# A change to a kernel

A Trainium2 kernel in Tile for eight cores. Each change is traced through the code before it is run; then its result is given, and at the end why.

## The inputs

From the reference program:

~~~python
kernel_name = 'mk_adaln_ffn_d1_seqx_r4_3d3f42'
~~~

The reference program's inputs, by name, type and shape, before any split over the cores:

~~~text
x: bfloat16 [64, 64, 256]
cond_256: bfloat16 [64, 64]
L0_cond_rms_w: bfloat16 [256]
L0_cond_wg_W: bfloat16 [256, 8]
L0_cond_wg_b: bfloat16 [8]
L0_cond_gg_W: bfloat16 [64, 8]
L0_cond_gg_b: bfloat16 [8]
L0_cond_W1: bfloat16 [8, 256, 512]
L0_cond_b1: bfloat16 [8, 512]
L0_cond_W2: bfloat16 [8, 512, 512]
L0_cond_b2: bfloat16 [8, 512]
L0_cond_W3: bfloat16 [8, 512, 256]
L0_cond_b3: bfloat16 [8, 256]
L0_ffn_weight: bfloat16 [256, 256]
L0_ffn_bias: bfloat16 [256]
~~~

## The kernel

This version passes the check below.

~~~python
from concourse import bass, mybir
from concourse.libnrt import PhysicalAddress, get_dma_mask_from_physical, logical_to_physical_core_id
F32 = mybir.dt.float32
BF16 = mybir.dt.bfloat16
FP16 = mybir.dt.float16
U32 = mybir.dt.uint32
I32 = mybir.dt.int32
ACT = mybir.ActivationFunctionType
OP = mybir.AluOpType
AX = mybir.AxisListType
ENG = mybir.EngineType
GROUPS = [list(range(8))]
MAGIC = 1536.0
CAP = 256
LIMIT = 256
def input_shard_spec():
    ax = ("core_a", "core_b", "hbm")
    return {"x": (ax, None, None), "cond_256": (ax, None)}
def kernel(tc, ins, outs):
    nc = tc.nc
    out = outs[0]
    x, cond = ins["x"], ins["cond_256"]
    E = 8
    V, S, T, G, D = nc.vector, nc.scalar, nc.tensor, nc.gpsimd, nc.sync
    with (
        tc.sbuf_pool(name="const", bufs=1) as const,
        tc.sbuf_pool(name="wts", bufs=8) as wts,
        tc.sbuf_pool(name="act", bufs=2) as actp,
        tc.psum_pool(name="pacc", bufs=1) as pacc,
        tc.psum_pool(name="ps", bufs=6) as ps,
    ):
        def ptile(shape, dt, name):
            return ps.tile(shape, dt, name=name, tag="ps")
        xk = const.tile([128, 4, 256], BF16, name="xk")
        wg = const.tile([128, 2, 8], BF16, name="wg")
        rw = const.tile([128, 2], BF16, name="rw")
        condb = const.tile([8, 64], BF16, name="condb")
        gg = const.tile([66, 8], BF16, name="gg")
        b12 = const.tile([16, 512], BF16, name="b12")
        b3b = const.tile([8, 256], BF16, name="b3b")
        fw = const.tile([128, 2, 256], BF16, name="fw")
        fb = const.tile([128, 256], BF16, name="fb")
        W1s = [wts.tile([128, 2, 512], BF16, name="w1") for _ in range(E)]
        W2s = [wts.tile([128, 4, 512], BF16, name="w2") for _ in range(E)]
        W3s = [wts.tile([128, 4, 256], BF16, name="w3") for _ in range(E)]
        def load_expert(e):
            D.dma_start(out=W1s[e][:], in_=ins["L0_cond_W1"][e].rearrange("(p c) m -> p c m", c=2))
            D.dma_start(out=W2s[e][:], in_=ins["L0_cond_W2"][e].rearrange("(p c) m -> p c m", c=4))
            D.dma_start(out=W3s[e][:], in_=ins["L0_cond_W3"][e].rearrange("(p c) m -> p c m", c=4))
        with tc.manual_schedule(engines={ENG.SP}):
            D.dma_start(out=xk[:], in_=x[:, :, :].rearrange("b s h -> (b s) h").rearrange("(p t) h -> p t h", t=4))
            D.dma_start(out=wg[:], in_=ins["L0_cond_wg_W"][:, :].rearrange("(p c) e -> p c e", c=2))
            D.dma_start(out=rw[:], in_=ins["L0_cond_rms_w"][:].rearrange("(p c) -> p c", c=2))
            D.dma_start(out=condb[:], in_=cond[:, :])
            D.dma_start(out=gg[0:64, :], in_=ins["L0_cond_gg_W"][:, :])
            D.dma_start(out=b12[0:8, :], in_=ins["L0_cond_b1"][:, :])
            D.dma_start(out=b12[8:16, :], in_=ins["L0_cond_b2"][:, :])
            load_expert(0)
            D.dma_start(out=b3b[:], in_=ins["L0_cond_b3"][:, :])
            for e in range(1, E):
                load_expert(e)
                if e == 2:
                    D.dma_start(out=fw[:], in_=ins["L0_ffn_weight"][:, :].rearrange("(c p) k -> p c k", p=128))
                    D.dma_start(out=fb[:], in_=ins["L0_ffn_bias"][:].unsqueeze(0).broadcast_to([128, 256]))
        ident = const.tile([128, 128], BF16, name="ident")
        tri = const.tile([128, 128], BF16, name="tri")
        onesb = const.tile([128, 128], BF16, name="onesb")
        ones128 = const.tile([128, 128], F32, name="ones128")
        iot8 = const.tile([128, 4, 8], F32, name="iot8")
        iota512 = const.tile([128, 512], FP16, name="iota512")
        R = const.tile([128, 4, 8, 2], FP16, name="R")
        h2s = [const.tile([128, 4, CAP], BF16, name=f"h2_{i}") for i in range(2)]
        ys = [const.tile([128, 2, 256], BF16, name=f"y_{i}") for i in range(2)]
        eps = const.tile([128, 1], F32, name="eps")
        condT = const.tile([66, 8, 16], BF16, name="condT")
        identf = const.tile([128, 128], F32, name="identf")
        xb = const.tile([128, 4, 256], F32, name="xb")
        one1 = const.tile([1, 1], I32, name="one1")
        magic = const.tile([128, 1], F32, name="magic")
        negm = const.tile([1, 128], FP16, name="negm")
        pwarm = ptile([128, 128], F32, "pwarm")
        def warm(n):
            for _ in range(n):
                T.matmul(pwarm[:], lhsT=onesb[:], rhs=onesb[:], start=True, stop=True, skip_group_check=True)
        with tc.manual_schedule(engines={ENG.Pool, ENG.DVE, ENG.Activation, ENG.PE}):
            S.preload_act_table_set("natural_log_exp_and_others")
            G.memset(ident[:], 0.0)
            G.affine_select(out=ident[:], in_=ident[:], compare_op=OP.not_equal, fill=1.0, base=0,
                            pattern=[[-1, 128]], channel_multiplier=1)
            G.dma_start(out=gg[64:65, :], in_=ins["L0_cond_gg_b"][:].unsqueeze(0))
            G.dma_start(out=gg[65:66, :], in_=ins["L0_cond_wg_b"][:].unsqueeze(0))
            G.memset(tri[:], 0.0)
            G.affine_select(out=tri[:], in_=tri[:], compare_op=OP.is_ge, fill=1.0, base=0,
                            pattern=[[-1, 128]], channel_multiplier=1)
            G.iota(iot8[:], pattern=[[0, 4], [1, 8]], base=0, channel_multiplier=0, allow_small_or_imprecise_dtypes=True)
            G.iota(iota512[:], pattern=[[1, 512]], base=1, channel_multiplier=0, allow_small_or_imprecise_dtypes=True)
            G.iota(R[:, :, :, 0], pattern=[[128, 4], [0, 8]], base=1, channel_multiplier=1, allow_small_or_imprecise_dtypes=True)
            V.memset(onesb[:], 1.0)
            V.memset(one1[:], 1)
            V.memset(eps[:], 1e-6)
            V.memset(magic[:], MAGIC)
            V.memset(negm[:], -MAGIC)
            V.memset(condT[64:66, :, :], 1.0)
            warm(22)
            for t_ in h2s + ys:
                V.memset(t_[:], 0.0)
            V.memset(ones128[:], 1.0)
            V.tensor_scalar(identf[:], ident[:], 1.0 / 127.0, None, op0=OP.mult)
            ssq = const.tile([128, 4], F32, name="ssq")
            junk = const.tile([128, 256], F32, name="junk")
            for t in range(4):
                S.activation(junk[:], xk[:, t, :], ACT.Square, accum_out=ssq[:, t:t + 1])
            pts = [ptile([128, 512], BF16, "pst") for _ in range(2)]
            for c in range(2):
                for t in range(4):
                    T.transpose(pts[c][:, t * 128:(t + 1) * 128], xk[:, t, c::2], ident[:])
            pc = ptile([64, 8], BF16, "pc")
            warm(2)
            wgf = const.tile([128, 2, 8], F32, name="wgf")
            wghl = const.tile([128, 2, 16], BF16, name="wghl")
            V.tensor_tensor(wgf[:], wg[:], rw[:].unsqueeze(2).broadcast_to([128, 2, 8]), op=OP.mult)
            V.tensor_copy(wghl[:, :, 0:8], wgf[:])
            V.tensor_tensor(wghl[:, :, 8:16], wgf[:], wghl[:, :, 0:8], op=OP.subtract)
            xT = const.tile([128, 2, 512], BF16, name="xT")
            for c in range(2):
                V.tensor_copy(xT[:, c, :], pts[c][:])
            rstd = const.tile([128, 4], F32, name="rstd")
            S.activation(rstd[:], ssq[:], ACT.Ln, bias=eps[:], scale=1.0 / 256.0)
            S.activation(rstd[:], rstd[:], ACT.Exp, scale=-0.5)
            pl = ptile([128, 4, 8], F32, "pl")
            for c in range(2):
                for t in range(4):
                    for h in range(2):
                        T.matmul(pl[:, t, :], lhsT=xT[:, c, t * 128:(t + 1) * 128], rhs=wghl[:, c, h * 8:h * 8 + 8],
                                 start=(t == 0 and c == 0 and h == 0), stop=(c == 1 and h == 1), skip_group_check=True)
                if c == 0:
                    warm(1)
                    T.transpose(pc[:], condb[:], ident[0:8, 0:8])
                    V.tensor_copy(condT[0:64, :, :], pc[:].unsqueeze(2).broadcast_to([64, 8, 16]))
            warm(2)
            pg = ptile([128, 8], F32, "pg")
            T.matmul(pg[:], lhsT=condT[:].rearrange("p a b -> p (a b)"), rhs=gg[:], start=True, stop=True)
            gen = const.tile([128, 8], F32, name="gen")
            S.copy(gen[:], pg[:])
            warm(2)
            pbb = ptile([128, 4, 16], BF16, "pbb")
            for c in range(4):
                T.transpose(pbb[:, c, :], b12[:, c::4], ident[0:16, 0:16])
            bb = const.tile([128, 4, 16], F32, name="bb")
            S.copy(bb[:], pbb[:])
            warm(21)
            lg = const.tile([128, 4, 8], F32, name="lg")
            V.tensor_tensor(lg[:], pl[:], rstd[:].unsqueeze(2).broadcast_to([128, 4, 8]), op=OP.mult)
            V.tensor_tensor(lg[:], lg[:], gen[:].unsqueeze(1).broadcast_to([128, 4, 8]), op=OP.add)
            top = const.tile([128, 4, 8], F32, name="top")
            topi = const.tile([128, 4, 8], U32, name="topi")
            for t in range(4):
                V.max(top[:, t, :], lg[:, t, :])
            for t in range(4):
                V.max_index(topi[:, t, :], top[:, t, :], lg[:, t, :])
            topf = const.tile([128, 4, 2], F32, name="topf")
            V.tensor_copy(topf[:], topi[:, :, 0:2])
            m0 = const.tile([128, 4, 8], F32, name="m0")
            m1 = const.tile([128, 4, 8], F32, name="m1")
            V.tensor_tensor(m0[:], iot8[:], topf[:, :, 0:1].broadcast_to([128, 4, 8]), op=OP.is_equal)
            V.tensor_tensor(m1[:], iot8[:], topf[:, :, 1:2].broadcast_to([128, 4, 8]), op=OP.is_equal)
            M = const.tile([128, 4, 8], BF16, name="M")
            V.tensor_tensor(M[:], m0[:], m1[:], op=OP.add)
            pp = ptile([128, 5, 8], F32, "pp")
            T.matmul(pp[:, 0:4, :], lhsT=tri[:], rhs=M[:], start=True, stop=False, skip_group_check=True)
            for k in range(4):
                nb = 4 - k
                T.matmul(pp[:, k + 1:5, :], lhsT=onesb[:], rhs=M[:, k:k + 1, :].broadcast_to([128, nb, 8]),
                         start=False, stop=(k == 3), skip_group_check=True)
            ex = const.tile([128, 4, 8], F32, name="ex")
            V.tensor_tensor(ex[:], top[:], top[:, :, 0:1].broadcast_to([128, 4, 8]), op=OP.subtract)
            S.activation(ex[:], ex[:], ACT.Exp)
            cnt = const.tile([1, 33], I32, name="cnt")
            late = const.tile([128, 4, 8], BF16, name="late")
            gt = const.tile([1, 8], F32, name="gt")
            V.tensor_scalar(cnt[:, 0:8], pp[0:1, 4, :], 1.0, float(CAP), op0=OP.max, op1=OP.min)
            posm = const.tile([128, 4, 8], F32, name="posm")
            V.scalar_tensor_tensor(posm[:], pp[:, 0:4, :], 1.0, M[:], op0=OP.add, op1=OP.mult)
            V.tensor_scalar(late[:], pp[:, 0:4, :], 128.0, None, op0=OP.is_ge)
            warm(8)
            pn = ptile([1, 8], F32, "pn")
            for tt in range(4):
                T.matmul(pn[:], lhsT=onesb[:, 0:1], rhs=late[:, tt, :], start=(tt == 0), stop=(tt == 3))
        why = "counts of a 0/1 mask over 512 tokens, clamped above"
        _, (one_v,) = nc.values_load_multi_w_load_instructions(
            one1[0:1, 0:1], engines=[ENG.PE, ENG.Activation, ENG.DVE], min_val=1, max_val=1,
            skip_runtime_bounds_check_because="a constant")
        def shapes(eng, vals, base, mk):
            regs = [eng.shape_register(base + e) for e in range(E)]
            for h in range(2):
                eng.move_shape(regs[4 * h:4 * h + 4], [mk(v) for v in vals[4 * h:4 * h + 4]])
            return regs
        one = lambda v: [(1, v), (1, one_v), (1, one_v), (1, one_v)]
        back = lambda v: [(-1, v), (1, one_v), (1, one_v), (1, one_v)]
        two = lambda v: [(1, v), (CAP, 2), (1, one_v), (1, one_v)]
        pct = ptile([8, 512], BF16, "pct")
        cwT = const.tile([8, 512], BF16, name="cwT")
        cT = [pacc.tile([128, 512], F32, name=f"cT{hc}") for hc in range(2)]
        P = [None] * E
        xg = [None] * E
        gs = [None] * E
        pt_ = [None] * E
        tws = [None] * E
        def gen_P(e, *tts):
            if not tts or tts[0] == 0:
                P[e] = actp.tile([128, 4, CAP], BF16, name="P", bufs=3)
            for tt in tts or range(4):
                V.tensor_scalar(P[e][:, tt, :], iota512[:, 0:CAP], posm[:, tt, e:e + 1], None, op0=OP.is_equal)
        def gather(e):
            g = gs[e] = ptile([128, 2, CAP], F32, "g")
            for hc in range(2):
                for tt in range(4):
                    T.matmul(g[:, hc, :].shape_from_register(peA[e]), lhsT=xk[:, tt, hc::2],
                             rhs=P[e][:, tt, :].shape_from_register(peA[e]), start=(tt == 0), stop=(tt == 3))
        def gather_evac(e):
            g = gs[e]
            xg[e] = actp.tile([128, 2, CAP], BF16, name="xg")
            if e == 0:
                S.activation(xg[e][:, 0, :].shape_from_register(acA[e]), g[:, 0, :].shape_from_register(acA[e]), ACT.Copy)
                V.tensor_copy(xg[e][:, 1, :].shape_from_register(dvA[e]), g[:, 1, :].shape_from_register(dvA[e]))
            else:
                S.activation(xg[e][:].shape_from_register(acG[e]), g[:].shape_from_register(acG[e]), ACT.Copy)
        def tokw(e):
            tw = ptile([128, 2, 2], F32, "tw")
            for j in range(2):
                for tt in range(4):
                    T.matmul(tw[:, j, :], lhsT=P[e][:, tt, j * 128:(j + 1) * 128], rhs=R[:, tt, e, :],
                             start=(tt == 0), stop=(tt == 3))
            tws[e] = actp.tile([128, 2, 2], F32, name="tws")
            V.tensor_copy(tws[e][:], tw[:])
        def gen_PT(e):
            pt_[e] = actp.tile([128, 2, 512], BF16, name="ptw", bufs=3)
            V.tensor_scalar(pt_[e][:, 0, :], iota512[:], tws[e][:, 0, 0:1], tws[e][:, 0, 1:2], op0=OP.is_equal, op1=OP.mult)
            V.tensor_scalar(pt_[e][:, 1, ::-1].shape_from_register(dvC[e]), iota512[:, ::-1].shape_from_register(dvC[e]),
                            tws[e][:, 1, 0:1], tws[e][:, 1, 1:2], op0=OP.is_equal, op1=OP.mult)
        def evac_relu(e, dst, src, bias, m):
            if m % 2 == 0:
                S.activation(dst.shape_from_register(acA[e]), src.shape_from_register(acA[e]), ACT.Relu, bias=bias)
            else:
                V.tensor_scalar(dst.shape_from_register(dvA[e]), src.shape_from_register(dvA[e]), bias, 0.0, op0=OP.add, op1=OP.max)
        def l1(e, mid=None):
            h1 = actp.tile([128, 4, CAP], BF16, name="h1")
            for m in range(4):
                p1 = ptile([128, CAP], F32, "p1")
                for c in range(2):
                    T.matmul(p1[:].shape_from_register(peA[e]), lhsT=W1s[e][:, c, m::4],
                             rhs=xg[e][:, c, :].shape_from_register(peA[e]), start=(c == 0), stop=(c == 1))
                evac_relu(e, h1[:, m, :], p1[:], bb[:, m, e:e + 1], m)
                if mid and m == 1:
                    mid()
            return h1
        def l2(e, h1):
            h2 = h2s[e % 2]
            for m in range(4):
                p2 = ptile([128, CAP], F32, "p2")
                for c in range(4):
                    T.matmul(p2[:].shape_from_register(peA[e]), lhsT=W2s[e][:, c, m::4],
                             rhs=h1[:, c, :].shape_from_register(peA[e]), start=(c == 0), stop=(c == 3))
                evac_relu(e, h2[:, m, :], p2[:], bb[:, m, 8 + e:9 + e], m)
            return h2
        def l3(e, h2):
            y = ys[e % 2]
            for j in range(2):
                py = ptile([128, 256], F32, "py")
                for c in range(4):
                    o_, r_ = py[:], W3s[e][:, c, :]
                    if j:
                        o_, r_ = o_.shape_from_register(peL[e]), r_.shape_from_register(peL[e])
                    T.matmul(o_, lhsT=h2[:, c, j * 128:(j + 1) * 128], rhs=r_, start=(c == 0), stop=(c == 3))
                if j:
                    V.tensor_copy(y[:, j, :].shape_from_register(dvL[e]), py[:].shape_from_register(dvL[e]))
                else:
                    S.copy(y[:, j, :], py[:])
        def l3_last(e, h2):
            y = ys[e % 2]
            for hc in range(2):
                cs = slice(hc * 128, hc * 128 + 128)
                for j in range(2):
                    py = ptile([128, 128], F32, "py")
                    for c in range(4):
                        T.matmul(py[:], lhsT=h2[:, c, j * 128:(j + 1) * 128], rhs=W3s[e][:, c, cs], start=(c == 0), stop=(c == 3))
                    (V.tensor_copy if j else S.copy)(y[:, j, cs], py[:])
        def combine_half(e, hc):
            y = ys[e % 2]
            for j in range(2):
                o_ = cT[hc][:, ::-1] if j else cT[hc][:]
                reg = (peC1 if j else peC0)[e]
                T.matmul(o_.shape_from_register(reg), lhsT=y[:, j, hc * 128:(hc + 1) * 128],
                         rhs=(pt_[e][:, j, ::-1] if j else pt_[e][:, j, :]).shape_from_register(reg), start=False,
                         stop=(e == E - 1 and j == 1), skip_group_check=True)
        def combine(e):
            for hc in range(2):
                combine_half(e, hc)
        fabs = const.tile([128, 2], F32, name="fabs")
        wsc = const.tile([128, 1], F32, name="wsc")
        thr = const.tile([128, 2], F32, name="thr")
        qpos = const.tile([128, 2, 256], BF16, name="qpos")
        qw = const.tile([128, 2, 256], BF16, name="qw")
        qwT = const.tile([128, 2, 256], FP16, name="qwT")
        csum = const.tile([1, 256], FP16, name="csum")
        ones16 = const.tile([128, 1], FP16, name="ones16")
        def ffn_w(e):
            if e == 1:
                V.memset(ones16[:], 1.0)
            if e in (1, 2):
                V.tensor_reduce(fabs[:, e - 1:e], fw[:, e - 1, :], AX.X, OP.add, apply_absolute_value=True)
            if e == 3:
                pw = ptile([128, 2], F32, "pw")
                T.matmul(pw[:], lhsT=ones128[:], rhs=fabs[:], start=True, stop=True)
                V.tensor_reduce(wsc[:], pw[:], AX.X, OP.add)
                V.tensor_scalar(wsc[:], wsc[:], 1.0 / 65536.0, None, op0=OP.mult)
                V.tensor_scalar(thr[:, 0:1], wsc[:], 0.5, None, op0=OP.mult)
                V.tensor_scalar(thr[:, 1:2], wsc[:], -0.5, None, op0=OP.mult)
                V.tensor_scalar(qpos[:], fw[:], thr[:, 1:2], None, op0=OP.is_lt)
            if e in (4, 5):
                V.scalar_tensor_tensor(qw[:, e - 4, :], fw[:, e - 4, :], thr[:, 0:1], qpos[:, e - 4, :], op0=OP.is_gt, op1=OP.subtract)
            if e == 6:
                for c in range(2):
                    pq = ptile([128, 256], BF16, "pq")
                    for oc in range(2):
                        T.transpose(pq[:, oc * 128:(oc + 1) * 128], qw[:, oc, c * 128:(c + 1) * 128], ident[:])
                    S.copy(qwT[:, c, :], pq[:])
            if e == 7:
                pcs = ptile([1, 256], F32, "pcs")
                for c in range(2):
                    T.matmul(pcs[:], lhsT=ones16[:], rhs=qwT[:, c, :], start=(c == 0), stop=(c == 1))
                S.copy(csum[:], pcs[:])
        am = const.tile([128, 2], F32, name="am")
        Po = const.tile([128, 4, 256], BF16, name="Po")
        xo = const.tile([128, 2, 256], BF16, name="xo")
        two_ = const.tile([128, 2, 2], F32, name="two_")
        pto = const.tile([128, 2, 512], BF16, name="pto")
        ho = [const.tile([128, 4, 256], BF16, name=f"ho{i}") for i in range(2)]
        yo = const.tile([128, 2, 256], BF16, name="yo")
        W1o = const.tile([128, 2, 512], BF16, name="W1o")
        W2o = const.tile([128, 4, 512], BF16, name="W2o")
        W3o = const.tile([128, 4, 256], BF16, name="W3o")
        pose = const.tile([128, 4], F32, name="pose")
        Re = const.tile([128, 4, 2], FP16, name="Re")
        be = const.tile([128, 4, 2], F32, name="be")
        def overflow_expert(e, pf):
            es = bass.ds(e, 1)
            D.dma_start(out=W1o[:], in_=ins["L0_cond_W1"][es].rearrange("a (p c) m -> p (a c) m", c=2))
            D.dma_start(out=W2o[:], in_=ins["L0_cond_W2"][es].rearrange("a (p c) m -> p (a c) m", c=4))
            D.dma_start(out=W3o[:], in_=ins["L0_cond_W3"][es].rearrange("a (p c) m -> p (a c) m", c=4))
            V.tensor_copy(pose[:], posm[:, :, es].rearrange("p t a -> p (t a)"))
            V.tensor_copy(Re[:], R[:, :, es, :].rearrange("p t a k -> p t (a k)"))
            V.tensor_copy(be[:, :, 0:1], bb[:, :, bass.ds(e, 1)])
            V.tensor_copy(be[:, :, 1:2], bb[:, :, bass.ds(e + 8, 1)])
            for tt in range(4):
                V.tensor_scalar(Po[:, tt, :], iota512[:, 256:512], pose[:, tt:tt + 1], None, op0=OP.is_equal)
            for hc in range(2):
                for tt in range(4):
                    T.matmul(pf[:, hc, :], lhsT=xk[:, tt, hc::2], rhs=Po[:, tt, :], start=(tt == 0), stop=(tt == 3), skip_group_check=True)
            S.copy(xo[:], pf[:])
            for j in range(2):
                for tt in range(4):
                    T.matmul(pf[:, j, 0:2], lhsT=Po[:, tt, j * 128:(j + 1) * 128], rhs=Re[:, tt, :],
                             start=(tt == 0), stop=(tt == 3), skip_group_check=True)
            V.tensor_copy(two_[:], pf[:, :, 0:2])
            for j in range(2):
                V.tensor_scalar(pto[:, j, :], iota512[:], two_[:, j, 0:1], two_[:, j, 1:2], op0=OP.is_equal, op1=OP.mult)
            for k, (src, dst, nk, W) in enumerate(((xo, ho[0], 2, W1o), (ho[0], ho[1], 4, W2o))):
                for m in range(4):
                    for c in range(nk):
                        T.matmul(pf[:, m % 2, :], lhsT=W[:, c, m::4], rhs=src[:, c, :], start=(c == 0), stop=(c == nk - 1), skip_group_check=True)
                    S.activation(dst[:, m, :], pf[:, m % 2, :], ACT.Relu, bias=be[:, m, k:k + 1])
            for j in range(2):
                for c in range(4):
                    T.matmul(pf[:, j, :], lhsT=ho[1][:, c, j * 128:(j + 1) * 128], rhs=W3o[:, c, :], start=(c == 0), stop=(c == 3), skip_group_check=True)
            S.copy(yo[:], pf[:])
            for hc in range(2):
                for j in range(2):
                    T.matmul(cT[hc][:], lhsT=yo[:, j, hc * 128:(hc + 1) * 128], rhs=pto[:, j, :], start=False, stop=True, skip_group_check=True)
        def overflow():
            pf = ptile([128, 2, 256], F32, "pf")
            with tc.If(most > LIMIT):
                with tc.For_i(0, E, 1, hint_engines=()) as e:
                    overflow_expert(e, pf)
        den = const.tile([128, 4], F32, name="den")
        pw2 = const.tile([128, 4, 2], F32, name="pw2")
        cwbf = const.tile([128, 4, 8], BF16, name="cwbf")
        with tc.manual_schedule(engines={ENG.DVE, ENG.Activation, ENG.PE}):
            _, n_e = nc.values_load_multi_w_load_instructions(
                cnt[0:1, 0:8], engines=[ENG.PE, ENG.Activation, ENG.DVE], min_val=1, max_val=CAP, skip_runtime_bounds_check_because=why)
            peA = shapes(T, n_e, 0, one)
            acA = shapes(S, n_e, 0, one)
            gen_P(0)
            V.tensor_reduce(cnt[:, 8:9], pp[0:1, 4, :], AX.X, OP.max)
            V.tensor_scalar(gt[:], pp[0:1, 4, :], 128.0, None, op0=OP.is_gt)
            V.tensor_scalar(cnt[:, 17:25], pn[:], 1.0, None, op0=OP.max)
            V.tensor_scalar(cnt[:, 25:33], pn[:], -1.0, 512.0, op0=OP.mult, op1=OP.add)
            V.tensor_scalar(cnt[:, 9:17], gt[:], 255.0, 1.0, op0=OP.mult, op1=OP.add)
            dvA = shapes(V, n_e, 0, one)
            warm(8)
            gather(0)
            gen_P(1, 0)
            gather_evac(0)
            _, vals = nc.values_load_multi_w_load_instructions(
                cnt[0:1, 8:33], engines=[ENG.PE, ENG.Activation, ENG.DVE, ENG.Pool, ENG.SP], min_val=1, max_val=512,
                skip_runtime_bounds_check_because=why)
            most = vals[0]
            warm(6)
            gen_P(1, 1, 2)
            h1 = l1(0, mid=lambda: gen_P(1, 3))
            peL = shapes(T, vals[1:9], 8, one)
            acG = shapes(S, n_e, 8, two)
            dvL = shapes(V, vals[1:9], 8, one)
            gather(1)
            gather_evac(1)
            peC1 = shapes(T, vals[9:17], 24, back)
            dvC = shapes(V, vals[9:17], 16, back)
            V.tensor_reduce(den[:], ex[:], AX.X, OP.add)
            V.reciprocal(den[:], den[:])
            V.tensor_tensor(pw2[:], ex[:, :, 0:2], den[:].unsqueeze(2).broadcast_to([128, 4, 2]), op=OP.mult)
            V.tensor_tensor(m0[:], m0[:], pw2[:, :, 0:1].broadcast_to([128, 4, 8]), op=OP.mult)
            V.tensor_tensor(m1[:], m1[:], pw2[:, :, 1:2].broadcast_to([128, 4, 8]), op=OP.mult)
            h2 = l2(0, h1)
            V.tensor_tensor(R[:, :, :, 1], m0[:], m1[:], op=OP.add)
            V.tensor_tensor(cwbf[:], m0[:], m1[:], op=OP.add)
            gen_P(2)
            peC0 = shapes(T, vals[17:25], 16, one)
            l3(0, h2)
            tokw(0)
            tokw(1)
            for e in range(1, E - 1):
                h1 = l1(e)
                if e == 1:
                    gen_PT(0)
                    for t in range(4):
                        T.transpose(pct[:, t * 128:(t + 1) * 128], cwbf[:, t, :], ident[:])
                    S.copy(cwT[:], pct[:])
                gather(e + 1)
                gather_evac(e + 1)
                h2 = l2(e, h1)
                if e == 1:
                    gen_PT(1)
                tokw(e + 1)
                if e + 2 < E:
                    gen_P(e + 2)
                if e == 1:
                    for hc in range(2):
                        T.matmul(cT[hc][:], lhsT=b3b[:, hc * 128:(hc + 1) * 128], rhs=cwT[:], start=True, stop=False, skip_group_check=True)
                ffn_w(e)
                combine(e - 1)
                gen_PT(e + 1)
                l3(e, h2)
            h1 = l1(E - 1)
        overflow()
        with tc.manual_schedule(engines={ENG.DVE, ENG.Activation, ENG.PE}):
            h2 = l2(E - 1, h1)
            ffn_w(E - 1)
            combine(E - 2)
            l3_last(E - 1, h2)
            for hc in range(2):
                combine_half(E - 1, hc)
                V.tensor_reduce(am[:, hc:hc + 1], cT[hc][:], AX.X, OP.max, apply_absolute_value=True)
        G.tensor_tensor(xb[:], xk[:], fb[:].unsqueeze(1).broadcast_to([128, 4, 256]), op=OP.add)
        amx = const.tile([128, 1], F32, name="amx")
        ga = const.tile([128, 8], F32, name="ga")
        isc = const.tile([128, 1], F32, name="isc")
        inv = const.tile([128, 1], F32, name="inv")
        sc = const.tile([128, 1], F32, name="sc")
        spans = (slice(0, 128), slice(128, 256), slice(256, 512))
        q1 = [[const.tile([128, 256], FP16, name=f"q1_{c}{h}") for h in range(3)] for c in range(2)]
        q1c = [[const.tile([128, 256], FP16, name=f"q1c_{c}{h}") for h in range(3)] for c in range(2)]
        o = [const.tile([128, 256], BF16, name=f"o{t}") for t in range(4)]
        every = const.tile([128, 4, 8, 256], BF16, name="every")
        with tc.manual_schedule(engines={ENG.PE, ENG.DVE, ENG.Activation}):
            pmx = ptile([128, 2, 128], F32, "pmx")
            for hc in range(2):
                T.matmul(pmx[:, hc, :], lhsT=am[:, hc:hc + 1].broadcast_to([128, 128]), rhs=identf[:], start=True, stop=True)
            V.tensor_reduce(amx[:], pmx[:], AX.XY, OP.max)
            po = [ptile([128, 256], F32, "po") for _ in range(4)]
            for t in range(4):
                T.matmul(po[t][:], lhsT=negm[:], rhs=csum[:], start=True, stop=False)
            pwarm2 = ptile([128, 128], F32, "pwarm2")
            for _ in range(30):
                T.matmul(pwarm2[:], lhsT=onesb[:], rhs=onesb[:], start=True, stop=True, skip_group_check=True)
        with tc.collective(replica_groups=GROUPS, shared_outs=[ga[:]], sems=1) as cc:
            (recv,) = cc.sems
            inc = cc.remote_dma_broadcast_einops(ga[:], amx[:], remote_sem=recv, repeat="R p f -> S p (R f)")
            cc.wait_inc(recv, inc, acquire=[ga[:]])
        with tc.manual_schedule(engines={ENG.PE, ENG.DVE, ENG.Activation, ENG.Pool}):
            V.tensor_reduce(isc[:], ga[:], AX.X, OP.max)
            V.reciprocal(inv[:], isc[:])
            V.tensor_tensor(sc[:], isc[:], wsc[:], op=OP.mult)
            def quant(h):
                w = spans[h].stop - spans[h].start
                V.tensor_scalar(q1[0][h][:, 0:w], cT[0][:, spans[h]], inv[:], MAGIC, op0=OP.mult, op1=OP.add)
                S.activation(q1[1][h][:, 0:w], cT[1][:, spans[h]], ACT.Identity, bias=magic[:], scale=inv[:])
            def clamp(h):
                w = spans[h].stop - spans[h].start
                for c in range(2):
                    V.tensor_scalar(q1c[c][h][:, 0:w], q1[c][h][:, 0:w], MAGIC - 128.0, MAGIC + 127.0, op0=OP.max, op1=OP.min)
            def ffn(t):
                h, off = (t, 0) if t < 2 else (2, (t - 2) * 128)
                for c in range(2):
                    T.matmul(po[t][:], lhsT=q1c[c][h][:, off:off + 128], rhs=qwT[:, c, :], start=False, stop=(c == 1))
            def store(t):
                V.scalar_tensor_tensor(o[t][:], po[t][:], sc[:], xb[:, t, :], op0=OP.mult, op1=OP.add)
            quant(0)
            quant(1)
            clamp(0)
            ffn(0)
            clamp(1)
            ffn(1)
            store(0)
            quant(2)
            clamp(2)
            ffn(2)
            ffn(3)
            for t in range(1, 4):
                store(t)
        rows = out[:, :, :].rearrange("b s h -> (b s h)").rearrange("(r p t f) -> t p r f", r=8, p=128, t=4)
        with tc.collective(replica_groups=GROUPS, shared_outs=[every[:]], sems=8) as cc:
            for arm in tc.SwitchCoreId([ENG.Pool, ENG.SP], n=256):
                rank = arm.logical % 8
                phys = [logical_to_physical_core_id(arm.logical % 128 - rank + r, arm.node_id_4, trn_type="TRN2") for r in range(8)]
                masks = [get_dma_mask_from_physical(p, phys[0]) for p in phys]
                count = [bin(m).count("1") for m in masks]
                if rank:
                    to = PhysicalAddress.from_phys(phys[0])
                    for t in range(4):
                        cc.remote_dma(every[:, t, rank, :], o[t][:], remote_sem=cc.sems[t if rank >= 4 else 4 + t],
                                      pid=to.pnc, routing_id=to.rid, dma_engine_mask=masks[rank])
                else:
                    cc.wait_entry_barrier(synchronizes=[every[:]])
                    for t in range(4):
                        cc.wait_inc(cc.sems[t], sum(count[4:]), acquire=[every[:, t, 4:8, :]])
                    for t in range(4):
                        cc.wait_inc(cc.sems[4 + t], sum(count[1:4]), acquire=[every[:, t, 1:4, :]])
                    def own(t):
                        D.dma_start(out=rows[t][:, 0, :], in_=o[t][:])
                    def put(t, lo, hi):
                        D.dma_start(out=rows[t][:, lo:hi, :], in_=every[:, t, lo:hi, :])
                    own(0)
                    put(0, 1, 4)
                    own(1)
                    put(1, 1, 4)
                    put(0, 4, 8)
                    own(2)
                    put(2, 1, 4)
                    own(3)
                    put(3, 1, 4)
                    for t in range(1, 4):
                        put(t, 4, 8)
~~~

## The check

Each version is built for the chip and then run in the instruction-level simulator with its race detector on. The run must end, and the outputs must be finite and agree with the reference within bounds. A version can fail by a data race, a semaphore race, a deadlock, NaN or inf, wrong values, a read of memory that it has not written, or a refusal by the build. The simulator fills memory that was never written with NaN and refuses most reads of bytes that still belong to an earlier tile. Tile gives a tile its slot at its first write; tiles of one tag take their slots in the order in which the code first writes them, while other ready work may be reordered; a deadlock over slots is found when the kernel is built.

## Change 1, to the kernel above

~~~diff
--- before.py
+++ after.py
@@ -12,7 +12,7 @@
 GROUPS = [list(range(8))]
 MAGIC = 1536.0
 CAP = 256
-LIMIT = 256
+CHUNK = 128
 def input_shard_spec():
     ax = ("core_a", "core_b", "hbm")
     return {"x": (ax, None, None), "cond_256": (ax, None)}
@@ -24,7 +24,6 @@
     V, S, T, G, D = nc.vector, nc.scalar, nc.tensor, nc.gpsimd, nc.sync
     with (
         tc.sbuf_pool(name="const", bufs=1) as const,
-        tc.sbuf_pool(name="wts", bufs=8) as wts,
         tc.sbuf_pool(name="act", bufs=2) as actp,
         tc.psum_pool(name="pacc", bufs=1) as pacc,
         tc.psum_pool(name="ps", bufs=6) as ps,
@@ -40,13 +39,14 @@
         b3b = const.tile([8, 256], BF16, name="b3b")
         fw = const.tile([128, 2, 256], BF16, name="fw")
         fb = const.tile([128, 256], BF16, name="fb")
-        W1s = [wts.tile([128, 2, 512], BF16, name="w1") for _ in range(E)]
-        W2s = [wts.tile([128, 4, 512], BF16, name="w2") for _ in range(E)]
-        W3s = [wts.tile([128, 4, 256], BF16, name="w3") for _ in range(E)]
+        W1a = const.tile([128, E, 2, 512], BF16, name="W1a")
+        W2a = const.tile([128, E, 4, 512], BF16, name="W2a")
+        W3a = const.tile([128, E, 4, 256], BF16, name="W3a")
+        W1s, W2s, W3s = ([w[:, e] for e in range(E)] for w in (W1a, W2a, W3a))
         def load_expert(e):
-            D.dma_start(out=W1s[e][:], in_=ins["L0_cond_W1"][e].rearrange("(p c) m -> p c m", c=2))
-            D.dma_start(out=W2s[e][:], in_=ins["L0_cond_W2"][e].rearrange("(p c) m -> p c m", c=4))
-            D.dma_start(out=W3s[e][:], in_=ins["L0_cond_W3"][e].rearrange("(p c) m -> p c m", c=4))
+            D.dma_start(out=W1s[e], in_=ins["L0_cond_W1"][e].rearrange("(p c) m -> p c m", c=2))
+            D.dma_start(out=W2s[e], in_=ins["L0_cond_W2"][e].rearrange("(p c) m -> p c m", c=4))
+            D.dma_start(out=W3s[e], in_=ins["L0_cond_W3"][e].rearrange("(p c) m -> p c m", c=4))
         with tc.manual_schedule(engines={ENG.SP}):
             D.dma_start(out=xk[:], in_=x[:, :, :].rearrange("b s h -> (b s) h").rearrange("(p t) h -> p t h", t=4))
             D.dma_start(out=wg[:], in_=ins["L0_cond_wg_W"][:, :].rearrange("(p c) e -> p c e", c=2))
@@ -178,6 +178,11 @@
             cnt = const.tile([1, 33], I32, name="cnt")
             late = const.tile([128, 4, 8], BF16, name="late")
             gt = const.tile([1, 8], F32, name="gt")
+            ranked = const.tile([1, 16], F32, name="ranked")
+            over = const.tile([1, 16], F32, name="over")
+            order = const.tile([1, 8], F32, name="order")
+            todo = const.tile([1, 16], I32, name="todo")
+            pos2 = const.tile([128, 4, 16], F32, name="pos2")
             V.tensor_scalar(cnt[:, 0:8], pp[0:1, 4, :], 1.0, float(CAP), op0=OP.max, op1=OP.min)
             posm = const.tile([128, 4, 8], F32, name="posm")
             V.scalar_tensor_tensor(posm[:], pp[:, 0:4, :], 1.0, M[:], op0=OP.add, op1=OP.mult)
@@ -331,57 +336,58 @@
                     T.matmul(pcs[:], lhsT=ones16[:], rhs=qwT[:, c, :], start=(c == 0), stop=(c == 1))
                 S.copy(csum[:], pcs[:])
         am = const.tile([128, 2], F32, name="am")
-        Po = const.tile([128, 4, 256], BF16, name="Po")
-        xo = const.tile([128, 2, 256], BF16, name="xo")
-        two_ = const.tile([128, 2, 2], F32, name="two_")
-        pto = const.tile([128, 2, 512], BF16, name="pto")
-        ho = [const.tile([128, 4, 256], BF16, name=f"ho{i}") for i in range(2)]
-        yo = const.tile([128, 2, 256], BF16, name="yo")
+        Po = const.tile([128, 4, CHUNK], BF16, name="Po")
+        xo = const.tile([128, 2, CHUNK], BF16, name="xo")
+        two_ = const.tile([128, 2], F32, name="two_")
+        pto = const.tile([128, 512], BF16, name="pto")
+        ho = [const.tile([128, 4, CHUNK], BF16, name=f"ho{i}") for i in range(2)]
+        yo = const.tile([128, 256], BF16, name="yo")
         W1o = const.tile([128, 2, 512], BF16, name="W1o")
         W2o = const.tile([128, 4, 512], BF16, name="W2o")
         W3o = const.tile([128, 4, 256], BF16, name="W3o")
         pose = const.tile([128, 4], F32, name="pose")
         Re = const.tile([128, 4, 2], FP16, name="Re")
         be = const.tile([128, 4, 2], F32, name="be")
-        def overflow_expert(e, pf):
-            es = bass.ds(e, 1)
-            D.dma_start(out=W1o[:], in_=ins["L0_cond_W1"][es].rearrange("a (p c) m -> p (a c) m", c=2))
-            D.dma_start(out=W2o[:], in_=ins["L0_cond_W2"][es].rearrange("a (p c) m -> p (a c) m", c=4))
-            D.dma_start(out=W3o[:], in_=ins["L0_cond_W3"][es].rearrange("a (p c) m -> p (a c) m", c=4))
-            V.tensor_copy(pose[:], posm[:, :, es].rearrange("p t a -> p (t a)"))
+        def overflow_chunk(k):
+            _, (ek,) = nc.values_load_multi_w_load_instructions(
+                todo[0:1, bass.ds(k + 8, 1)], engines=[ENG.DVE], min_val=0, max_val=7, skip_runtime_bounds_check_because="three bits")
+            _, (rk,) = nc.values_load_multi_w_load_instructions(
+                todo[0:1, bass.ds(k, 1)], engines=[ENG.DVE], min_val=0, max_val=15, skip_runtime_bounds_check_because="four bits")
+            es = bass.ds(ek, 1)
+            V.tensor_copy(pose[:], pos2[:, :, bass.ds(rk, 1)].rearrange("p t a -> p (t a)"))
+            for tt in range(4):
+                V.tensor_scalar(Po[:, tt, :], iota512[:, 256:256 + CHUNK], pose[:, tt:tt + 1], None, op0=OP.is_equal)
+            V.tensor_copy(W1o[:], W1a[:, es].rearrange("p a c m -> p (a c) m"))
             V.tensor_copy(Re[:], R[:, :, es, :].rearrange("p t a k -> p t (a k)"))
-            V.tensor_copy(be[:, :, 0:1], bb[:, :, bass.ds(e, 1)])
-            V.tensor_copy(be[:, :, 1:2], bb[:, :, bass.ds(e + 8, 1)])
+            V.tensor_copy(be[:, :, 0:1], bb[:, :, es])
+            V.tensor_copy(be[:, :, 1:2], bb[:, :, bass.ds(ek + 8, 1)])
+            po_ = ptile([128, 2, CHUNK], F32, "po_")
+            for hc in range(2):
+                for tt in range(4):
+                    T.matmul(po_[:, hc, :], lhsT=xk[:, tt, hc::2], rhs=Po[:, tt, :], start=(tt == 0), stop=(tt == 3), skip_group_check=True)
+            S.copy(xo[:], po_[:])
+            V.tensor_copy(W2o[:], W2a[:, es].rearrange("p a c m -> p (a c) m"))
+            pt2 = ptile([128, 2], F32, "pt2")
             for tt in range(4):
-                V.tensor_scalar(Po[:, tt, :], iota512[:, 256:512], pose[:, tt:tt + 1], None, op0=OP.is_equal)
-            for hc in range(2):
-                for tt in range(4):
-                    T.matmul(pf[:, hc, :], lhsT=xk[:, tt, hc::2], rhs=Po[:, tt, :], start=(tt == 0), stop=(tt == 3), skip_group_check=True)
-            S.copy(xo[:], pf[:])
-            for j in range(2):
-                for tt in range(4):
-                    T.matmul(pf[:, j, 0:2], lhsT=Po[:, tt, j * 128:(j + 1) * 128], rhs=Re[:, tt, :],
-                             start=(tt == 0), stop=(tt == 3), skip_group_check=True)
-            V.tensor_copy(two_[:], pf[:, :, 0:2])
-            for j in range(2):
-                V.tensor_scalar(pto[:, j, :], iota512[:], two_[:, j, 0:1], two_[:, j, 1:2], op0=OP.is_equal, op1=OP.mult)
-            for k, (src, dst, nk, W) in enumerate(((xo, ho[0], 2, W1o), (ho[0], ho[1], 4, W2o))):
+                T.matmul(pt2[:], lhsT=Po[:, tt, :], rhs=Re[:, tt, :], start=(tt == 0), stop=(tt == 3))
+            V.tensor_copy(two_[:], pt2[:])
+            V.tensor_scalar(pto[:], iota512[:], two_[:, 0:1], two_[:, 1:2], op0=OP.is_equal, op1=OP.mult)
+            V.tensor_copy(W3o[:], W3a[:, es].rearrange("p a c m -> p (a c) m"))
+            for i, (src, dst, nk, W) in enumerate(((xo, ho[0], 2, W1o), (ho[0], ho[1], 4, W2o))):
                 for m in range(4):
+                    pm = ptile([128, CHUNK], F32, "pm")
                     for c in range(nk):
-                        T.matmul(pf[:, m % 2, :], lhsT=W[:, c, m::4], rhs=src[:, c, :], start=(c == 0), stop=(c == nk - 1), skip_group_check=True)
-                    S.activation(dst[:, m, :], pf[:, m % 2, :], ACT.Relu, bias=be[:, m, k:k + 1])
-            for j in range(2):
-                for c in range(4):
-                    T.matmul(pf[:, j, :], lhsT=ho[1][:, c, j * 128:(j + 1) * 128], rhs=W3o[:, c, :], start=(c == 0), stop=(c == 3), skip_group_check=True)
-            S.copy(yo[:], pf[:])
-            for hc in range(2):
-                for j in range(2):
-                    T.matmul(cT[hc][:], lhsT=yo[:, j, hc * 128:(hc + 1) * 128], rhs=pto[:, j, :], start=False, stop=True, skip_group_check=True)
+                        T.matmul(pm[:], lhsT=W[:, c, m::4], rhs=src[:, c, :], start=(c == 0), stop=(c == nk - 1))
+                    S.activation(dst[:, m, :], pm[:], ACT.Relu, bias=be[:, m, i:i + 1])
+            py = ptile([128, 256], F32, "pyo")
+            for c in range(4):
+                T.matmul(py[:], lhsT=ho[1][:, c, :], rhs=W3o[:, c, :], start=(c == 0), stop=(c == 3))
+            S.copy(yo[:], py[:])
+            for hc in range(2):
+                T.matmul(cT[hc][:], lhsT=yo[:, hc * 128:(hc + 1) * 128], rhs=pto[:], start=False, stop=True, skip_group_check=True)
         def overflow():
-            pf = ptile([128, 2, 256], F32, "pf")
-            with tc.If(most > LIMIT):
-                with tc.For_i(0, E, 1, hint_engines=()) as e:
-                    overflow_expert(e, pf)
+            with tc.For_i(0, n_over, 1, hint_engines=()) as k:
+                overflow_chunk(k)
         den = const.tile([128, 4], F32, name="den")
         pw2 = const.tile([128, 4, 2], F32, name="pw2")
         cwbf = const.tile([128, 4, 8], BF16, name="cwbf")
@@ -391,7 +397,12 @@
             peA = shapes(T, n_e, 0, one)
             acA = shapes(S, n_e, 0, one)
             gen_P(0)
-            V.tensor_reduce(cnt[:, 8:9], pp[0:1, 4, :], AX.X, OP.max)
+            V.scalar_tensor_tensor(ranked[:, 0:8], pp[0:1, 4, :], 16.0, iot8[0:1, 0, :], op0=OP.mult, op1=OP.add)
+            V.tensor_scalar(ranked[:, 8:16], ranked[:, 0:8], 8.0 - 16.0 * CHUNK, None, op0=OP.add)
+            V.tensor_scalar(over[:], ranked[:], 16.0 * CAP + 15.5, None, op0=OP.is_gt)
+            V.tensor_reduce(cnt[:, 8:9], over[:], AX.X, OP.add)
+            V.tensor_scalar(pos2[:, :, 0:8], posm[:], 0.0, None, op0=OP.add)
+            V.tensor_scalar(pos2[:, :, 8:16], posm[:], -float(CHUNK), None, op0=OP.add)
             V.tensor_scalar(gt[:], pp[0:1, 4, :], 128.0, None, op0=OP.is_gt)
             V.tensor_scalar(cnt[:, 17:25], pn[:], 1.0, None, op0=OP.max)
             V.tensor_scalar(cnt[:, 25:33], pn[:], -1.0, 512.0, op0=OP.mult, op1=OP.add)
@@ -402,9 +413,9 @@
             gen_P(1, 0)
             gather_evac(0)
             _, vals = nc.values_load_multi_w_load_instructions(
-                cnt[0:1, 8:33], engines=[ENG.PE, ENG.Activation, ENG.DVE, ENG.Pool, ENG.SP], min_val=1, max_val=512,
+                cnt[0:1, 8:33], engines=[ENG.PE, ENG.Activation, ENG.DVE, ENG.Pool, ENG.SP], min_val=0, max_val=512,
                 skip_runtime_bounds_check_because=why)
-            most = vals[0]
+            n_over = vals[0]
             warm(6)
             gen_P(1, 1, 2)
             h1 = l1(0, mid=lambda: gen_P(1, 3))
@@ -415,6 +426,10 @@
             gather_evac(1)
             peC1 = shapes(T, vals[9:17], 24, back)
             dvC = shapes(V, vals[9:17], 16, back)
+            V.max(order[:], ranked[:])
+            V.tensor_copy(todo[:, 8:16], order[:])
+            V.tensor_scalar(todo[:, 0:8], todo[:, 8:16], 15, None, op0=OP.bitwise_and)
+            V.tensor_scalar(todo[:, 8:16], todo[:, 8:16], 7, None, op0=OP.bitwise_and)
             V.tensor_reduce(den[:], ex[:], AX.X, OP.add)
             V.reciprocal(den[:], den[:])
             V.tensor_tensor(pw2[:], ex[:, :, 0:2], den[:].unsqueeze(2).broadcast_to([128, 4, 2]), op=OP.mult)
~~~

### Trace

1. The hunks, in the diff's order.
 - `LIMIT` goes and `CHUNK = 128` arrives.
 - Pool `wts` goes. `W1a`, `W2a`, `W3a` become const tiles with the expert as dim 1, and `W1s` and the others become slices of them.
 - New tiles are `ranked`, `over`, `order` (F32), `todo` (I32) and `pos2` (F32, [128,4,16]).
 - The overflow buffers shrink to 128 columns. `overflow_chunk(k)` loads `ek` and `rk` on DVE, copies weights from SBUF, and uses tiles of tag `ps` inside the loop.
 - `tc.If(most > LIMIT)` goes, and the loop end becomes `n_over`.
 - `cnt[:, 8:9]` becomes a sum of 0/1 flags.
 - The load of `cnt[0:1, 8:33]` takes `min_val=0`.
 - `order` and `todo` are built on DVE.

2. Weights. The old pool held 8 x (2048 + 4096 + 2048) = 65536 bytes per partition, and the new tiles hold the same 65536. `W1s[e]` has shape [128,2,512], so `W1s[e][:, c, m::4]` is [128,128] as before. Each expert has its own bytes, written once by `load_expert(e)`, so no slot is reused. A dynamic read of `W1a[:, es]` covers any expert and has to follow all eight loads, which are all issued before it in the code. The overflow tiles shrink, so space closes.

3. Does the flag arithmetic select the right chunks? `iot8[0:1, 0, :]` is 0..7 from the Pool iota. `ranked[0:8]` = 16*count + e.
 - Count 256, e 7: 4103, not above 4111.5.
 - Count 257, e 0: 4112, above it.
 - `ranked[8:16]` = 16*(count-128) + e + 8. Count 384, e 7 gives 4111, not above. Count 385, e 0 gives 4120, above.
 The largest value is 16*512 + 7 = 8199, exact in fp32. The low four bits are e or e+8.

4. How many trips are possible? The mask has two ones per token, so the counts sum to 1024. At most three experts exceed 256 and at most two exceed 384. Two experts at 512 give four flags. Three above 256 leave at most 510 for the third, and since the second chunks need 385 each, 385 + 385 leaves 254, so three plus two cannot occur. `n_over` is at most 4, within the eight of `order`.

5. Does `V.max(order[:], ranked[:])` order them usefully? It takes the eight largest of 16, in descending order. The flagged values are exactly those above one threshold, so they come first. The eight `ranked[0:8]` values are at least 0, so no negative second-chunk value enters the top eight. Hence `todo` holds non-negative integers before masking. `todo[:, 0:8]` is masked with 15 from 8:16, and only then is 8:16 masked with 7 in place. The Trainium skill (the page on DVE scalar operands and raw-bit mode) says bitwise operations are exact on the 32-bit lane with a raw immediate; input, output and the integer constant all agree with that.

6. Are those DVE chains ordered? The VectorE page warns that a following DVE operation can read stale data without a semaphore. `ranked` to `over` to `cnt`, and `order` to `todo`, are all tile accesses whose read-after-write dependencies are tracked, so waits come with them. `manual_schedule` fixes order only. Closed.

7. Operands. `scalar_tensor_tensor(ranked[:, 0:8], pp[0:1, 4, :], 16.0, iot8[0:1, 0, :], ...)` has one PSUM tensor and one SBUF tensor, within the limit of one from PSUM. Both start at partition 0. Could `tensor_reduce(cnt[:, 8:9], over[:], AX.X, OP.add)` be a low-precision accumulation? The inputs are F32 0/1 values, the engine computes in fp32, and the output is a 4-byte int32 holding at most 4. The value is exact. Whether the builder objects to an int32 sum is not printed; the earlier reduce into this cell used `OP.max`, so this form is new.

8. `min_val=0` now covers the shape values too. The real numbers:
 - `gt*255+1` is 1 or 256.
 - `pn` is clamped to at least 1.
 - `512 - pn` is at least 128, as `pn` is at most 384.
 No shape is empty at run time. Only the declared range admits zero, and no printed line refuses that.

9. Dynamic indices. `todo[0:1, bass.ds(k, 1)]` has k from 0 to at most 3, and `k + 8` from 8 to 11, inside 16. The declared range of `n_over` reaches 512, wider than the truth, and a static range test on it is not printed. `rk` in 0..15 fits the 16 of `pos2`; `ek + 8` in 8..15 fits `bb`.

10. A loop trip by hand, count 512 for e = 2. `rk` = 2 selects `posm`, and iota columns 256:384 hold 257..384. `rk` = 10 selects `posm - 128`, matching ranks 385..512. Non-members have 0 or -128 and match nothing. Together with the first 256 positions each rank is covered once. Empty columns give `two_` = 0, `pto` zero everywhere, and finite `yo`, so they add nothing.

11. Producers inside the loop. `Po`, `xo`, `two_`, `pto`, `W1o`, `W2o`, `W3o`, `be`, `Re` are all written in full before use. `R[:, :, :, 1]`, `pos2` and `todo` are written before `overflow()`. `ek` and `rk` are loaded on DVE, and every access that uses them is a DVE copy. The PE and ACT operands are static.

12. PSUM. One trip uses `po_`, `pt2`, eight `pm` and `pyo`: 11 tiles over 6 slots, plus two banks for `cT`, making 8. Each has an evacuation before the tile five or six later. No `ps` tile from before the loop is read after it, and `po` and `pwarm2` come later. `pm` is [128,128] F32, 512 bytes. `po_` has two groups in a bank, the second starting after the first is finished; clearing bits leaves data, as the PSUM page says. Slots close without a cycle.

13. Accumulation into `cT` uses `start=False` on bits set by the bias matmul, and adds. The default back edge is a full barrier, so the second trip's writes to `W1o` do not meet reads of the first. `n_over` is loaded on all five engines, so the trip counts agree, zero included.

14. Weighing. The arithmetic, ordering, slots and coverage hold. The riskiest new access is the register-indexed read of `todo`, closed by the sum of 1024 that keeps k at most 3 and by the `V.max` order. What remains is refusal by the build over the int32 sum, the loose range of k or the zero lower bound on shapes; none is shown by a printed line. The forecast leans to a pass, with a build refusal as the main alternative.

Verdict before the run: it passes the check (chance of passing: 57 in 100).

### Result

The version was refused by the build.

~~~text
ValueError: Not accumulating in float32! This might be a precision bug. Fix or silence `with nc.allow_low_precision(reason=...):`
~~~

## Trying a fix

Step 7 left this open. `Not accumulating in float32!` fits `V.tensor_reduce(cnt[:, 8:9], over[:], AX.X, OP.add)`, the only additive reduce into `I32`. The repair sums into an F32 tile and converts with a copy; the other additive reduces write F32.

~~~diff
--- before.py
+++ after.py
@@ -181,4 +181,5 @@
             ranked = const.tile([1, 16], F32, name="ranked")
             over = const.tile([1, 16], F32, name="over")
+            nover = const.tile([1, 1], F32, name="nover")
             order = const.tile([1, 8], F32, name="order")
             todo = const.tile([1, 16], I32, name="todo")
@@ -401,5 +402,6 @@
             V.tensor_scalar(ranked[:, 8:16], ranked[:, 0:8], 8.0 - 16.0 * CHUNK, None, op0=OP.add)
             V.tensor_scalar(over[:], ranked[:], 16.0 * CAP + 15.5, None, op0=OP.is_gt)
-            V.tensor_reduce(cnt[:, 8:9], over[:], AX.X, OP.add)
+            V.tensor_reduce(nover[:], over[:], AX.X, OP.add)
+            V.tensor_copy(cnt[:, 8:9], nover[:])
             V.tensor_scalar(pos2[:, :, 0:8], posm[:], 0.0, None, op0=OP.add)
             V.tensor_scalar(pos2[:, :, 8:16], posm[:], -float(CHUNK), None, op0=OP.add)
~~~

The sum now has F32 input and output, and the copy converts an exact integer of at most 4, so this refusal should go. One 4-byte tile and one tracked dependency are added. The build stopped early, so a second refusal may have been hidden: the declared range of `k` reaches past the 16 columns of `todo`, and the shape values now admit 0. That keeps the chance moderate. Chance of passing: 62 in 100.

The patched version was refused by the build.

~~~text
IndexError: For AP AP { tensor: Py(0x7f9b19d7e200), offset: Int(0), ap: BoxedI64Pairs([[16, 1], [1, 16]]), const_val: None, runtime_checks: RuntimeChecks(None), dep_tracking_offset: None }, index DynSlice(start=RuntimeValue(val=BinaryOp(left=RuntimeValue(val=RegisterHandles(handles=(RegisterHandle(name="Pool_Pool_loop_I-1264_var_Pool_snap_1265", engine=Pool), RegisterHandle(name="Activation_Activation_loop_I-1264_var_Activation_snap_1265", engine=Activation), RegisterHandle(name="PE_PE_loop_I-1264_var_PE_snap_1265", engine=PE), RegisterHandle(name="DVE_DVE_loop_I-1264_var_DVE_snap_1265", engine=DVE), RegisterHandle(name="SP_SP_loop_I-1264_var_SP_snap_1265", engine=SP))), min_val=0, max_val=511, guaranteed_mod_val=0, out_of_modulus=1), right=RuntimeValue(val=8, min_val=8, max_val=8, guaranteed_mod_val=0, out_of_modulus=8), op=add), min_val=8, max_val=519, guaranteed_mod_val=0, out_of_modulus=1), size=1, step=1), with start_max=519, for dimension 1 is out of range [0, 16). This range may be overly conservative - you can refine it with nc.s_assert_within/ge/le()
~~~

### A second try, on top of the first

The int32 refusal is gone; the first cause held, and a second fault it hid now shows. The message's AP `[[16, 1], [1, 16]]` is `todo`, indexed by `bass.ds(k + 8, 1)`. `vals[0]` inherits `max_val=512` from the shared load, so `For_i(0, n_over, 1)` gives `k` a maximum of 511, and adding 8 gives `start_max=519` against `[0, 16)`. The change set this off by making that cell a loop end. `bass.ds(k, 1)` breaks by the same range. `n_over` needs its own true bound: counts sum to 1024, so three experts above 256 and two above 384 would need at least 385 + 385 + 257 = 1027. Hence at most 4 flags, `k` at most 3, `k + 8` at most 11. A separate load bounds both reads at their source and gives the shape values back `min_val=1`.

~~~diff
--- before.py
+++ after.py
@@ -415,18 +415,20 @@
             gen_P(1, 0)
             gather_evac(0)
+            _, (n_over,) = nc.values_load_multi_w_load_instructions(
+                cnt[0:1, 8:9], engines=[ENG.PE, ENG.Activation, ENG.DVE, ENG.Pool, ENG.SP], min_val=0, max_val=4,
+                skip_runtime_bounds_check_because=why)
             _, vals = nc.values_load_multi_w_load_instructions(
-                cnt[0:1, 8:33], engines=[ENG.PE, ENG.Activation, ENG.DVE, ENG.Pool, ENG.SP], min_val=0, max_val=512,
+                cnt[0:1, 9:33], engines=[ENG.PE, ENG.Activation, ENG.DVE, ENG.Pool, ENG.SP], min_val=1, max_val=512,
                 skip_runtime_bounds_check_because=why)
-            n_over = vals[0]
             warm(6)
             gen_P(1, 1, 2)
             h1 = l1(0, mid=lambda: gen_P(1, 3))
-            peL = shapes(T, vals[1:9], 8, one)
+            peL = shapes(T, vals[0:8], 8, one)
             acG = shapes(S, n_e, 8, two)
-            dvL = shapes(V, vals[1:9], 8, one)
+            dvL = shapes(V, vals[0:8], 8, one)
             gather(1)
             gather_evac(1)
-            peC1 = shapes(T, vals[9:17], 24, back)
-            dvC = shapes(V, vals[9:17], 16, back)
+            peC1 = shapes(T, vals[8:16], 24, back)
+            dvC = shapes(V, vals[8:16], 16, back)
             V.max(order[:], ranked[:])
             V.tensor_copy(todo[:, 8:16], order[:])
@@ -442,5 +444,5 @@
             V.tensor_tensor(cwbf[:], m0[:], m1[:], op=OP.add)
             gen_P(2)
-            peC0 = shapes(T, vals[17:25], 16, one)
+            peC0 = shapes(T, vals[16:24], 16, one)
             l3(0, h2)
             tokw(0)
~~~

With `max_val=4` the indices of `todo` end at 3 and 11, inside 16; `rk` and `ek + 8` end at 15, inside `pos2` and `bb`. The 25 cells are still loaded once each, and the shifted slices name the same 24 shape cells. The new risks are a mistaken slice and the extra load call. The loop body beyond this index has not yet been built, so a further hidden refusal is the larger worry. Chance of passing: 72 in 100.

The patched version passed the check.

The patched version passes, though it was not run on a chip. The first run confirms that the F32 sum ends the int32 refusal; the last confirms the edits together. They cure both faults for the check, add one 4-byte tile, one copy and one separate load call, and give up no part of the change. That `bass.ds(k, 1)` would be refused alone is not shown, nor is restoring `min_val=1` shown to be needed.

## Why change 1 failed

Two rules of the build decide the case, and both come from its messages. A `tensor_reduce` with `OP.add` must write float32 unless low precision is explicitly allowed; exactness of the small sum does not count. Before the change that int32 cell was written with `OP.max`, which selects a value and sums nothing.

A dynamic index must fit its dimension over its whole declared range, whatever values the run can produce. Before the change the loop was `tc.For_i(0, E, 1, ...)`, with eight static trips, and `vals[0]` served only as the condition `most > LIMIT`, so its width indexed nothing.

On a chip. The build refuses this version, so no program exists and nothing reaches a chip.

The trace in hindsight. Step 7 stopped short. It asked whether the reduce could be "a low-precision accumulation" and answered with the value: 0/1 inputs and a total of at most 4. That shows the sum is harmless, not that the builder accepts it. The float32 rule is printed first in the message, but the int32 output, `OP.add` and the missing permission were there to read, and the step did note that the replaced reduce used `OP.max`.

Step 9 found the second fault's ground: a declared range up to 512 against the 16 columns of `todo`. It left the builder's test open, and the first try's run shows that such a test exists. Step 14 called that read "closed" by the token sum, but the builder sees only the declared range. The patched version states the bound of 4 in the load itself.

Step 8's zero lower bound was not what the build refused: the first try kept it, and its build got past the `shapes` calls to the index inside `overflow_chunk`. Step 14 named the int32 sum and the range of `k` among the possible refusals and still ranked them below a pass; that forecast was false. The counts in steps 3, 4 and 12 recount correctly.

To carry over. When a reduction into an integer tile changes from `OP.max` to `OP.add`, check the output dtype against the builder's float32-accumulation rule; an exact small sum does not exempt it. When a loaded value becomes a loop end, check the declared range of every index made from it, not only the values it can really take. Where the range is wider than those values, it may be narrowed at the load, or with the assertions that the message names, to a bound that is true; here the load skips the run-time check, so the bound of 4 rests on the count alone.
